# A change to a kernel

A Trainium2 kernel in raw Bass. Each change is traced through the code before it is run; then its result is given, and at the end why.

## The inputs

From the reference program:

~~~python
kernel_name = 'mk_xattn_ffn_d1_seqx_r8_2c07eb'
~~~

The reference program's inputs, by name, type and shape:

~~~text
x: float32 [16, 56, 256]
ctx_512: float32 [16, 1500, 64]
L0_xattn_Wq: float32 [256, 256]
L0_xattn_Wkv_expand: float32 [512, 64]
L0_xattn_Wout: float32 [256, 256]
L0_ffn_w_gate: float32 [1024, 256]
L0_ffn_w_up: float32 [1024, 256]
L0_ffn_w_down: float32 [256, 1024]
~~~

## The kernel

This version passes the check below. Parts that the changes do not touch are left out, as marked.

~~~python
from contextlib import ExitStack
from concourse import mybir
F32, BF16, F16 = mybir.dt.float32, mybir.dt.bfloat16, mybir.dt.float16
ALU = mybir.AluOpType
ACT = mybir.ActivationFunctionType
AX_X = mybir.AxisListType.X
P = 128
EPS = 1e-5
NEG = -3.0e38
MAGIC = 1.5 * 2.0 ** 23
CODED = MAGIC + 0x4600
NT_SLOT0 = 8
GU0 = NT_SLOT0
HT0 = GU0 + 2
DN0 = HT0 + 1
OP_SLOTS = [3, 4, 5, 6, 7, 8, 9]
AMAX_SLOTS = [4, 5, 6, 7, 8, 10, 11]
XQ_SLOTS = [5, 6, 7, 8, 10, 12, 13]
LN1_SLOTS = {-1: [1, 2], 0: [3], 1: [4], 2: [5], 3: [6]}
ABS_SLOTS = {(1, 'vector'): [0], (2, 'scalar'): [1], (3, 'scalar'): [2]}
MEAN_SLOTS = [2, 3, 4]
ROUND_SLOTS = [3, 3, 4, 4, 5, 5]
SIGN_SLOTS = [4, 4, 5, 5, 6, 6]
WARM_PRODUCTS = 9
WARM_MORE = {('wkvT', 1): 3, ('ctxT', 0): 1}
X_PARTS = [(0, 1), (1, 3), (3, 7)]
SYNC_LOADS = ['x0', 'ctx0', 'ctx1', 'x1', 'x2', 'f0', 'wo0', 'f1', 'f2']
ACT_LOADS = ['wkv0', 'ctx2', 'ctx3', 'wq0', 'tables']
K_FIRST, K_REST, K_ALL = (0, 1), (1, 4), (0, 4)
MISC_JOBS = {-1: [('wkvT', 0), ('wkvT', 1), ('ctxT', 0), ('wqT', 0), ('k', 0, K_FIRST, (0, 1)), ('xT', 0), ('q', 0, 1),
                  ('ctxT', 1)],
             0: [('k', 0, K_REST, (0,)), ('k', 1, K_ALL, (0,)), ('k', 0, K_REST, (1,)), ('k', 1, K_ALL, (1,)),
                 ('xT', 1), ('q', 1, 2), ('v', 0), ('v', 2)],
             1: [('xT', 2), ('xT', 3), ('q', 2, 4)],
             2: [('v', 1), ('v', 3)],
             3: [('woT', 0), ('xT', 4), ('xT', 5), ('q', 4, 6)],
             4: [('xT', 6)],
             5: [('q', 6, 8)]}
VECTOR_READS = [('wkvT', 1), ('ctxT', 0), ('k', 0, K_FIRST, (0, 1)), ('k', 0, K_REST, (1,)), ('k', 1, K_ALL, (1,)), ('xT', 1)]
SUB_BEHIND = {0: 2, 1: 2}
KEY_GROUPS = [[(1, 2), (2, 4)], [(0, 2), (2, 4)]]
WIDENINGS = {0: [(0, 0, 0), (0, 1, 0), (0, 0, 1), (0, 1, 1)],
             2: [(1, 0, 0), (1, 1, 0)],
             3: [(1, 0, 1), (1, 1, 1)]}
ROUNDER = [('gpsimd', 'gpsimd'), ('gpsimd', 'gpsimd'), ('gpsimd', 'gpsimd'), ('gpsimd', 'gpsimd'), ('gpsimd', 'gpsimd'),
           ('gpsimd', 'gpsimd'), ('vector', 'gpsimd')]
FINISHER = ['gpsimd', 'gpsimd', 'gpsimd', 'gpsimd', 'gpsimd', 'vector', 'vector']
def xattn_ffn(nc, x, ctx_512, wq, wkv, wout, w_gate, w_up, w_down, out):
    B, S, C = x.shape
    L = ctx_512.shape[2]
    I = w_gate.shape[0]
    HD = 16
    R = 3
    NB = 4
    NH = C // HD
    T = B * S
    NT = T // P
    HALVES = C // P
    NP = B // 2
    PJ = NP // 2
    Q = 64
    RH = Q // HD
    HV = HD + 1
    CT = 2 * 2 * S
    KT = PJ * 2 * S
    VB = 4
    NC8 = I // P
    GC = 512
    NG = I // GC
    HC = GC // P
    WN = I * C
    WF = WN // P
    PIECE = 1024
    NPIECE = WF // PIECE
    SCALE = float(HD) ** -0.5
    assert T % P == 0 and S <= Q and HALVES == 2 and NG == 2 and KT <= 512 and NT == 7 and L == Q and NP == GU0
    SLOTS = DN0 + NT
    OP_AT = {s: t for t, s in enumerate(OP_SLOTS)}
    AMAX_AT = {s: t for t, s in enumerate(AMAX_SLOTS)}
    for slots in (OP_SLOTS, AMAX_SLOTS, MEAN_SLOTS, ROUND_SLOTS, SIGN_SLOTS):
        assert slots == sorted(slots)
    assert len(OP_AT) == len(AMAX_AT) == NT
    DV = 1
    assert [t for s in sorted(LN1_SLOTS) for t in LN1_SLOTS[s]] == list(range(DV, NT)) and max(LN1_SLOTS) <= OP_SLOTS[0]
    K_JOBS = [job for s in sorted(MISC_JOBS) for job in MISC_JOBS[s] if job[0] == "k"]
    Q_JOBS = [job for s in sorted(MISC_JOBS) for job in MISC_JOBS[s] if job[0] == "q"]
    misc = {s: list(MISC_JOBS.get(s, [])) for s in range(-1, SLOTS)}
    for w in range(3):
        misc[MEAN_SLOTS[w]] += [("mean", w)]
    for t in range(NT):
        misc[XQ_SLOTS[t]] += [("xqT", t)]
    def ht_halves(t):
        return [("ht", t, 0), ("ht", t, 1)] if t == NT - 1 else [("ht", t, None)]
    misc_no = {job: n for n, job in enumerate(misc[-1])}
    for s in range(SLOTS):
        at_jobs = [("aT", s - 2)] if 0 <= s - 2 < NP - 1 else []
        tr_jobs = [("tr", s - 1, 0), ("tr", s - 1, 1)] if 0 <= s - 1 < NP else []
        op_jobs = [("op", OP_AT[s])] if s in OP_AT else []
        pv_jobs = [("pv", s - 1)] if 0 <= s - 1 < NP else []
        ht_jobs = ht_halves(s - HT0) if 0 <= s - HT0 < NT else []
        dn_jobs = [("dn", s - DN0)] if 0 <= s - DN0 < NT else []
        at_last = [("aT", NP - 1)] if s == NP else []
        for job in at_jobs + tr_jobs + misc[s] + op_jobs + pv_jobs + at_last + ht_jobs + dn_jobs:
            misc_no[job] = len(misc_no)
    def reader(job):
        return "vector" if job in VECTOR_READS else "scalar"
    with ExitStack() as ctx:
        def sb(name, shape, dt=F32):
            return ctx.enter_context(nc.sbuf_tensor(name, shape, dt))
        def sem(name):
            return ctx.enter_context(nc.semaphore(name))
# ... lines 112 to 118 left out
        xnT = sb("xnT", [P, HALVES, T])
        wqT = sb("wqT", [P, HALVES, C])
        woT = sb("woT", [P, HALVES, C])
        wkvT = sb("wkvT", [P, 2 * C])
        ctxT = sb("ctxT", [P, KT + Q - S])
        kT = sb("kT", [P, 2, HALVES, KT])
        k_wide = sb("k_wide", [P, 2, HALVES, RH, KT])
        qT = sb("qT", [P, HALVES, B, Q])
        v_wide = sb("v_wide", [P, B, NH // 2, 2 * HV])
# ... lines 128 to 136 left out
        causal = sb("causal", [P, S], BF16)
        head_mask = sb("head_mask", [P, 2 * RH])
        parity_mask = sb("parity_mask", [P, 2])
        minus_half = sb("minus_half", [P, 2])
# ... lines 141 to 163 left out
        hT = sb("hT", [P, 2, NC8, P], BF16)
        o_sb = k_wide[:, 0, 0, :, :].rearrange("p h k -> p (h k)").rearrange("p (t c) -> p t c", t=NT)
        g_sb = wf_sb[:, 0, :].rearrange("p (n i) -> p n i", n=2)
        h_int = wf_sb[:, 1, :].rearrange("p (n c i) -> p n c i", n=2, c=NG)
        SC = ctx.enter_context(nc.psum_tensor("sc", [P, 4, 512], F32))
        MI = [ctx.enter_context(nc.psum_tensor(f"bank{i}", [P, 512], F32)) for i in range(NB)]
# ... lines 170 to 183 left out
        veps_first, rstd_first, xn_first = sem("veps_first"), sem("rstd_first"), sem("xn_first")
        kw_ready = [[sem(f"kw_ready{c}{g}") for g in range(len(KEY_GROUPS[c]))] for c in range(2)]
        misc_written = sem("misc_written")
        misc_read = [sem(f"misc_read{i}") for i in range(NB)]
# ... lines 188 to 202 left out
        def rounded(t, c):
            e = ROUNDER[t][c]
            return hint_ready[e, c], sum(ROUNDER[i][c] == e for i in range(t + 1))
        def wait_read(eng, *jobs):
            for bank in range(NB):
                counts = [misc_no[j] // NB + 1 for j in jobs if misc_no[j] % NB == bank]
                if counts:
                    eng.wait_ge(misc_read[bank], max(counts))
        def misc_read_at(job):
            return misc_read[misc_no[job] % NB], misc_no[job] // NB + 1
        def finished(t):
            if FINISHER[t] == "vector":
                return misc_read_at(("dn", t))
            return o_ready, FINISHER[:t + 1].count("gpsimd")
        CONSTS = ["ident", "minus_half", "head_mask", "sel", "causal", "ident_h"]
        def const(eng, name):
            eng.wait_ge(const_ready, CONSTS.index(name) + 1)
        def x_part(t):
            return next(i for i, (a, b) in enumerate(X_PARTS) if a <= t < b)
        def widen(eng, ops, c, hf, g):
            j0, j1 = KEY_GROUPS[c][g]
            cols = slice(2 * S * j0, 2 * S * j1)
            n = 2 * S * (j1 - j0)
            const(eng, "head_mask")
            wait_read(eng, *[job for job in K_JOBS if job[1] == c and job[2][0] <= j0 < job[2][1] and hf in job[3]])
            ops.tensor_tensor(k_wide[:, c, hf, :, cols], kT[:, c, hf, None, cols].to_broadcast([P, RH, n]),
                              head_mask[:, 0:RH, None].to_broadcast([P, RH, n]),
                              ALU.mult).then_inc(kw_ready[c][g], 1)
        x_v = x.rearrange("b s c -> (b s) c").rearrange("(t p) c -> p t c", p=P)
        out_v = out.rearrange("b s c -> (b s) c").rearrange("(t p) c -> p t c", p=P)
        def round_h(eng, ops, engine, t, c):
            if ROUNDER[t][c] != engine:
                return
            eng.wait_ge(r_ready, t + 1)
            if t >= 2:
                eng.wait_ge(misc_written, misc_no[("ht", t - 2, None)] + 1)
            ops.tensor_scalar(h_int[:, t % 2, c, :], h_sb[:, t % 3, GC * c:GC * c + GC], r_tok[:, 1, t:t + 1], CODED,
                              ALU.mult, ALU.add).then_inc(hint_ready[engine, c], 1)
        block = ctx.enter_context(nc.Block())
        def load(eng, name):
            kind, i = (name[:-1], int(name[-1])) if name[-1].isdigit() else (name, 0)
            if kind == "x":
                a, b = X_PARTS[i]
                eng.dma_start(x_sb[:, a:b, :], x_v[:, a:b, :]).then_inc(x_in[i], 16)
            elif kind == "ctx":
                eng.dma_start(ctx_sb[S // 2 * i:S // 2 * i + S // 2, :, :],
                              ctx_512[i::4, 0:S, :].rearrange("b (k e) l -> k b (e l)", e=2)).then_inc(ctx_in, 16)
            elif kind == "wkv":
                eng.dma_start(wkv_sb[:, :, :], wkv.rearrange("(p o) c -> p o c", o=4)).then_inc(wkv_in, 16)
            elif kind == "wq":
                eng.dma_start(wq_sb[:, :, :], wq.rearrange("(o p) c -> p o c", p=P)).then_inc(wq_in, 16)
            elif kind == "wo":
                eng.dma_start(wo_sb[:, :, :], wout.rearrange("(o p) c -> p o c", p=P)).then_inc(wo_in, 16)
            else:
                w = (w_gate, w_up, w_down)[i]
                eng.dma_start(wf_sb[:, i, :].rearrange("p (a c) -> p a c", c=w.shape[1]),
                              w.rearrange("(a p) c -> p a c", p=P)).then_inc(wf_in[i], 16)
        def read_misc(eng, copy, job):
            n = misc_no[job]
            kind, i = job[0], job[1]
            bank = MI[n % NB]
            eng.wait_ge(misc_written, n + 1)
            if kind == "wkvT":
                last = copy(wkvT[:, :].rearrange("l (p o) -> l o p", o=4)[:, 2 * i:2 * i + 2, :],
                            bank[:, 0:2 * P].rearrange("l (o p) -> l o p", o=2))
            elif kind == "ctxT":
                last = copy(ctxT[:, KT // 2 * i:KT // 2 * i + KT // 2].rearrange("l (k e) -> l e k", e=2),
                            bank[:, 0:KT // 2].rearrange("l (e k) -> l e k", e=2))
            elif kind == "k" and job[2] == K_FIRST:
                const(eng, "head_mask")
                for hf in job[3]:
                    last = nc.vector.tensor_tensor(k_wide[:, i, hf, :, 0:2 * S],
                                                   bank[:, None, 2 * S * hf:2 * S * hf + 2 * S].to_broadcast([P, RH, 2 * S]),
                                                   head_mask[:, 0:RH, None].to_broadcast([P, RH, 2 * S]), ALU.mult)
            elif kind == "k":
                (j0, j1), hfs = job[2:]
                width = 2 * S * (j1 - j0)
                last = copy(kT[:, i, hfs[0]:hfs[-1] + 1, 2 * S * j0:2 * S * j1],
                            bank[:, 0:len(hfs) * width].rearrange("p (i k) -> p i k", i=len(hfs)))
            elif kind in ("wqT", "woT"):
                last = copy((wqT if kind == "wqT" else woT)[:, :, :],
                            bank[:, :].rearrange("p (i o) -> p i o", i=HALVES))
            elif kind == "xT":
                last = copy(xnT[:, :, P * i:P * i + P], bank[:, 0:C].rearrange("p (i o) -> p i o", i=HALVES))
            elif kind == "q":
                p0, p1 = job[1:]
                last = copy(qT[:, :, 2 * p0:2 * p1, 0:S],
                            bank[:, 0:2 * CT * (p1 - p0) // 2].rearrange("p (i b q) -> p i b q", i=HALVES, q=S), scale=SCALE)
            elif kind == "v":
                eng.wait_ge(pads_ready, 1)
                for par in range(2):
                    last = copy(v_wide[:, VB * i:VB * i + VB, :, HV * par:HV * par + HD],
                                bank[:, :].rearrange("p (b h d) -> p b h d", b=VB, d=HD),
                                scale=parity_mask[:, par:par + 1])
            elif kind == "mean":
                last = copy(w_scale[:, i:i + 1], bank[:, 0:1], bias=EPS)
            elif kind == "tr":
                if i >= 2:
                    eng.wait_ge(misc_written, misc_no[("pv", i - 2)] + 1)
                n0 = 4 * 2 * S * job[2]
                last = nc.scalar.activation(pT[:, i % 2, n0:n0 + 4 * 2 * S].rearrange("p (m b q) -> p m b q", m=4, b=2),
                                            bank[:, :].rearrange("p (m b q) -> p m b q", m=4, b=2)[:, :, :, 0:S], ACT.Exp)
            elif kind == "aT":
                last = copy(attnT[:, :, 2 * S * i:2 * S * i + 2 * S].rearrange("p i (b q) -> p i b q", b=2),
                            bank[:, 0:C].rearrange("p (i b q) -> p i b q", i=HALVES, b=2)[:, :, :, 0:S])
            elif kind == "xqT":
                codes = bank[:, :].bitcast(F16)[:, 0:C].rearrange("p (i o) -> p i o", i=HALVES)
                last = copy(xqT[:, i, :, :], codes, scale=256.0, bias=-1536.0)
            elif kind == "ht":
                if i >= 2:
                    eng.wait_ge(misc_written, misc_no[("dn", i - 2)] + 1)
                c0, c1 = (0, NC8) if job[2] is None else (HC * job[2], HC * job[2] + HC)
                codes = bank[:, :].bitcast(F16)[:, 0:P * (c1 - c0)]
                last = copy(hT[:, i % 2, c0:c1, :], codes.rearrange("p (c q) -> p c q", q=P), scale=256.0, bias=-1536.0)
            last.then_inc(misc_read[n % NB], 1)
        @block.sync
        def _(sp):
            for name in SYNC_LOADS:
                load(sp, name)
            for w in range(3):
                dst = wT[:, w, :, :, :].rearrange("p a k o -> p (a k) o") if w < 2 else \
                    wdT[:, :, :, :].rearrange("p k c o -> p (k c) o")
                sp.wait_ge(tern_ready, NPIECE * (w + 1))
                sp.dma_start_transpose(dst, tern[:, w, :]).then_inc(wt_in[w], 16)
            for t in range(NT):
                sp.wait_ge(*finished(t))
                sp.dma_start(out_v[:, t, :], o_sb[:, t, :]).then_inc(out_done, 16)
            sp.wait_ge(out_done, 16 * NT)
        @block.gpsimd
        def _(pool):
            def done(ins):
                ins.then_inc(const_ready, 1)
            def diagonal(ap, base, cols):
                return nc.gpsimd.affine_select(out=ap, in_=ap, compare_op=ALU.not_equal, fill=1.0, base=base,
                                               pattern=[[-1, cols]], channel_multiplier=1)
            own = sem("pool_chain")
            n = [0]
            def link(ins):
                n[0] += 1
                ins.then_inc(own, 1)
                pool.wait_ge(own, n[0])
            link(nc.gpsimd.memset(ident[:, :], 0.0))
            done(diagonal(ident[:, :], 0, P))
            done(nc.gpsimd.memset(minus_half[:, :], -0.5))
            link(nc.gpsimd.memset(head_mask[:, :], 1.0))
            link(nc.gpsimd.affine_select(out=head_mask[:, :], in_=head_mask[:, :], compare_op=ALU.is_ge, fill=0.0,
                                         base=0, pattern=[[-HD, 2 * RH]], channel_multiplier=1))
            link(nc.gpsimd.affine_select(out=head_mask[:, :], in_=head_mask[:, :], compare_op=ALU.is_ge, fill=0.0,
                                         base=HD - 1, pattern=[[HD, 2 * RH]], channel_multiplier=-1))
            done(nc.gpsimd.tensor_tensor(head_mask[:, 0:RH], head_mask[:, 0:RH], head_mask[:, RH:2 * RH], ALU.add))
            link(nc.gpsimd.memset(sel[:, :], 0.0))
            link(diagonal(sel[:, :], 0, Q))
# ... lines 355 to 358 left out
            done(nc.gpsimd.affine_select(out=causal[Q:, :], in_=causal[Q:, :], compare_op=ALU.is_ge, fill=NEG,
                                         base=0, pattern=[[-1, S]], channel_multiplier=1))
            const(pool, "causal")
            link(nc.gpsimd.memset(ident_h[:, :], 0.0))
            done(diagonal(ident_h[:, :], 0, P))
            def moments_to_factors(i):
                pool.wait_ge(mv_ready, i + 1)
                nc.gpsimd.tensor_scalar(veps[:, i:i + 1], mv[:, i:i + 1, 1], 1.0, EPS,
                                        ALU.mult, ALU.add).then_inc(veps_ready, 1)
                nc.gpsimd.tensor_scalar(negm[:, i:i + 1], mv[:, i:i + 1, 0], -1.0, 1.0,
                                        ALU.mult, ALU.mult).then_inc(negm_ready, 1)
            def power(i):
                pool.wait_ge(veps_ready, i + 1 - DV)
                nc.gpsimd.tensor_tensor(rstd[:, i:i + 1], veps[:, i:i + 1], minus_half[:, 0:1],
                                        ALU.pow).then_inc(rstd_ready, 1)
            def normalise(i, t, dst, ready):
                pool.wait_ge(negm_ready, i + 1 - DV)
                pool.wait_ge(rstd_ready, i + 1 - DV)
                nc.gpsimd.tensor_scalar(dst, x_sb[:, t, :], negm[:, i:i + 1], rstd[:, i:i + 1],
                                        ALU.add, ALU.mult).then_inc(ready, 1)
            def first_layer_norm(s):
                for t in LN1_SLOTS.get(s, []):
                    moments_to_factors(t)
                    power(t)
                    if t >= 4:
                        pool.wait_ge(misc_written, misc_no[("xT", t - 4)] + 1)
                    normalise(t, t, xn_sb[:, t % 4, :], xn_ready)
            for t in range(DV):
# ... lines 387 to 390 left out
            def widen_k(s):
                for c, hf, g in WIDENINGS.get(s, []):
                    widen(pool, nc.gpsimd, c, hf, g)
            def second_variance(s):
                if s in OP_AT:
                    moments_to_factors(NT + OP_AT[s])
            def second_rstd(s):
                if s in OP_AT:
                    power(NT + OP_AT[s])
            def second_layer_norm(s):
                if s in OP_AT:
                    t = OP_AT[s]
                    if t >= 2:
                        pool.wait_ge(y_amax_ready, t - 1)
                        pool.wait_ge(yint_ready, t - 1)
                    normalise(NT + t, t, y_sb[:, t % 2, :], yn_ready)
            def round_tokens(s):
                if s in AMAX_AT:
                    t = AMAX_AT[s]
                    pool.wait_ge(y_ready, t + 1)
                    if t >= 2:
                        pool.wait_ge(misc_written, misc_no[("xqT", t - 2)] + 1)
                    nc.gpsimd.tensor_scalar(y_int[:, t % 2, :], y_sb[:, t % 2, :], r_tok[:, 0, t:t + 1], CODED,
                                            ALU.mult, ALU.add).then_inc(yint_ready, 1)
            def round_weights(s):
                for i in range(3 * NPIECE):
                    if s == ROUND_SLOTS[i]:
                        w, c = divmod(i, NPIECE)
                        pool.wait_ge(w_inv_ready, w + 1)
                        piece = wf_sb[:, w, PIECE * c:PIECE * c + PIECE]
                        nc.gpsimd.tensor_scalar(piece, piece, w_inv[:, w:w + 1], MAGIC, ALU.mult,
                                                ALU.add).then_inc(w_int_ready, 1)
            def round_gated(s, c):
                t = s - GU0
                if 0 <= t < NT:
                    round_h(pool, nc.gpsimd, "gpsimd", t, c)
            def add_residual(s):
                t = s - DN0
                if 0 <= t < NT and FINISHER[t] != "vector":
                    wait_read(pool, ("dn", t))
                    nc.gpsimd.tensor_tensor(o_sb[:, t, :], o_sb[:, t, :], x_sb[:, t, :],
                                            ALU.add).then_inc(o_ready, 1)
# ... lines 433 to 449 left out
        def _(act):
            def load_tables(function):
                nc.scalar.activation(table_out[:, :], table_in[:, :], function)
            for name in ACT_LOADS:
# ... lines 454 to 456 left out
                else:
                    load(act, name)
            def copy(dst, src, scale=1.0, bias=0.0):
                return nc.scalar.activation(dst, src, ACT.Copy, scale=scale, bias=bias)
            for job in misc[-1]:
                if reader(job) == "scalar":
                    read_misc(act, copy, job)
            def read_misc_banks(s, first, last):
                jobs = [job for job in misc[s] if reader(job) == "scalar"]
                for job in jobs[first:last]:
                    read_misc(act, copy, job)
            def read_attention(u):
                if 0 <= u < NP:
                    read_misc(act, copy, ("aT", u))
            def exponentials(s):
                u = s - 1
                if 0 <= u < NP:
                    read_misc(act, copy, ("tr", u, 0))
                    read_misc(act, copy, ("tr", u, 1))
                if u == NP - 1:
                    load_tables(ACT.Silu)
            def sum_magnitudes(s):
                for w in ABS_SLOTS.get((s, "scalar"), []):
                    act.wait_ge(wf_in[w], 16)
                    nc.scalar.activation(tern[:, w, :], wf_sb[:, w, :], ACT.Abs,
                                         accum_out=asum[:, w:w + 1]).then_inc(asum_ready[w], 1)
            def ternary_signs(s):
                for i in range(3 * NPIECE):
                    if s == SIGN_SLOTS[i]:
                        act.wait_ge(w_int_ready, i + 1)
                        w, c = divmod(i, NPIECE)
                        cols = slice(PIECE * c, PIECE * c + PIECE)
                        nc.scalar.activation(tern[:, w, cols], wf_sb[:, w, cols], ACT.Sign,
                                             bias=minus_magic[:, :]).then_inc(tern_ready, 1)
            def silu_gate(s, c):
                t = s - GU0
                if 0 <= t < NT:
                    act.wait_ge(gu_scale_ready, t + 1)
                    j = 4 * t + 2 * c
                    act.wait_ge(gu_written, j + 1)
                    if t >= 2:
                        act.wait_ge(h_ready, NG * (t - 2) + c + 1)
                    nc.scalar.activation(g_sb[:, t % 2, GC * c:GC * c + GC], SC[:, j % 4, :], ACT.Silu,
                                         scale=s_out[:, 0, t:t + 1]).then_inc(silu_ready, 1)
            def read_gated(s):
                if 0 <= s - HT0 < NT:
                    read_misc(act, copy, ht_halves(s - HT0)[0])
            def scale_down_product(s):
                t = s - DN0
                if 0 <= t < NT and FINISHER[t] != "vector":
                    n = misc_no[("dn", t)]
                    act.wait_ge(misc_written, n + 1)
                    act.wait_ge(dn_scale_ready, t + 1)
                    nc.scalar.activation(o_sb[:, t, :], MI[n % NB][:, 0:C], ACT.Copy,
                                         scale=s_out[:, 2, t:t + 1]).then_inc(misc_read[n % NB], 1)
            for s in range(NT_SLOT0):
                read_attention(s - 2)
                exponentials(s)
                read_misc_banks(s, 0, None)
                ternary_signs(s)
                sum_magnitudes(s)
            for s in range(NT_SLOT0, SLOTS):
                if s == NT_SLOT0:
                    read_attention(s - 2)
                exponentials(s)
                read_misc_banks(s, 0, None)
                silu_gate(s, 0)
                if s == NT_SLOT0:
# ... lines 525 to 529 left out
        def _(dve):
            def copy(dst, src, scale=None, bias=None):
                if bias is not None:
                    return nc.vector.tensor_scalar(dst, src, 1.0 if scale is None else scale, bias, ALU.mult, ALU.add)
                if scale is not None:
                    return nc.vector.tensor_scalar(dst, src, scale, 1.0, ALU.mult, ALU.mult)
                return nc.vector.tensor_copy(dst, src)
            nc.vector.memset(table_in[:, :], 0.0).then_inc(table_in_ready, 1)
# ... lines 538 to 544 left out
            nc.vector.memset(qT[:, :, :, S:], 0.0)
            nc.vector.memset(ctxT[:, KT:], 0.0)
            nc.vector.memset(pT[:, :, NH // 2 * 2 * S:], 1.0)
            nc.vector.memset(shifted[:, :, :, S:], NEG).then_inc(pads_ready, 1)
            def ln1_moments(first, last):
                for t in range(first, last):
                    dve.wait_ge(x_in[x_part(t)], 16)
                    nc.vector.bn_stats(stats[:, t, :], x_sb[:, t, :]).then_inc(stats_ready, 1)
                for t in range(first, last):
                    dve.wait_ge(stats_ready, t + 1)
                    nc.vector.bn_aggr(mv[:, t, :], stats[:, t, :]).then_inc(mv_ready, 1)
            def scores_of(u):
                b = 2 * (u % 2)
                return SC[:, b:b + 2, 0:2 * CT].rearrange("p r (h k) -> p r h k", k=S)
            for t in range(DV):
                ln1_moments(t, t + 1)
                dve.wait_ge(mv_ready, t + 1)
                nc.vector.tensor_scalar(veps[:, t:t + 1], mv[:, t, 1:2], 1.0, EPS,
                                        ALU.mult, ALU.add).then_inc(veps_first, 1)
            for t in range(DV):
                dve.wait_ge(rstd_first, t + 1)
                nc.vector.tensor_scalar(xn_sb[:, t, :], x_sb[:, t, :], mv[:, t, 0:1], rstd[:, t:t + 1],
                                        ALU.subtract, ALU.mult).then_inc(xn_first, 1)
            for job in misc[-1]:
                if reader(job) == "vector":
                    read_misc(dve, copy, job)
            nc.vector.memset(mean_w[:, :], 1.0 / WN).then_inc(pads_ready, 1)
            for t in LN1_SLOTS[-1]:
                ln1_moments(t, t + 1)
            def read_misc_banks(s, first, last):
                jobs = [job for job in misc[s] if reader(job) == "vector"]
                for job in jobs[first:last]:
                    read_misc(dve, copy, job)
            def sum_magnitudes(s):
                for w in ABS_SLOTS.get((s, "vector"), []):
                    dve.wait_ge(wf_in[w], 16)
                    nc.vector.tensor_reduce(asum[:, w:w + 1], wf_sb[:, w, :], axis=AX_X, op=ALU.add,
                                            apply_absolute_value=True).then_inc(asum_ready[w], 1)
            def score_maxima(s):
                u = s
                if u < NP:
                    dve.wait_ge(scores_written, u + 1)
                    nc.vector.tensor_reduce(mx[:, u % R, :].rearrange("p (r h) -> p r h", r=2), scores_of(u), axis=AX_X,
                                            op=ALU.max).then_inc(max_ready, 1)
            def subtract_maxima(s):
                u = s
                if u < NP:
                    dve.wait_ge(max_ready, u + 1)
                    if u >= R:
                        dve.wait_ge(misc_written, misc_no[("tr", u - R, 1)] + 1)
                    nc.vector.tensor_tensor(shifted[:, u % R, :, 0:S].rearrange("p (r h) k -> p r h k", r=2),
                                            scores_of(u),
                                            mx[:, u % R, :].rearrange("p (r h) -> p r h", r=2)[:, :, :, None]
                                            .to_broadcast([P, 2, NH // 2, S]),
                                            ALU.subtract).then_inc(sub_ready, 1)
            def divide_by_sums(u):
                if 0 <= u < NP:
                    n = misc_no[("pv", u)]
                    sums = MI[n % NB][:, 0:NH * HV].rearrange("p (h d) -> p h d", h=NH)
                    dve.wait_ge(misc_written, n + 1)
                    nc.vector.reciprocal(rden[:, u % 2, :, None], sums[:, :, HD:HV]).then_inc(rden_ready, 1)
                    dve.wait_ge(rden_ready, u + 1)
                    if u >= 2:
                        dve.wait_ge(misc_written, misc_no[("aT", u - 2)] + 1)
                    nc.vector.tensor_tensor(attn[:, u % 2, :].rearrange("p (h d) -> p h d", h=NH), sums[:, :, 0:HD],
                                            rden[:, u % 2, :, None].to_broadcast([P, NH, HD]),
                                            ALU.mult).then_inc(misc_read[n % NB], 1)
            def first_moments(s):
                for t in LN1_SLOTS.get(s, []):
                    ln1_moments(t, t + 1)
            def add_attention(s):
                if s in OP_AT:
                    t = OP_AT[s]
                    n = misc_no[("op", t)]
                    dve.wait_ge(misc_written, n + 1)
                    nc.vector.tensor_tensor(x_sb[:, t, :], MI[n % NB][:, 0:C], x_sb[:, t, :],
                                            ALU.add).then_inc(misc_read[n % NB], 1)
            def second_stats(s):
                if s in OP_AT:
                    t = OP_AT[s]
                    wait_read(dve, ("op", t))
                    nc.vector.bn_stats(stats[:, NT + t, :], x_sb[:, t, :]).then_inc(stats_ready, 1)
            def second_moments(s):
                if s in OP_AT:
                    t = OP_AT[s]
                    dve.wait_ge(stats_ready, NT + t + 1)
                    nc.vector.bn_aggr(mv[:, NT + t, :], stats[:, NT + t, :]).then_inc(mv_ready, 1)
            def token_maxima(s):
                if s in AMAX_AT:
                    t = AMAX_AT[s]
                    dve.wait_ge(yn_ready, t + 1)
                    nc.vector.tensor_reduce(amax[:, 0, t:t + 1], y_sb[:, t % 2, :], axis=AX_X, op=ALU.max,
                                            apply_absolute_value=True).then_inc(y_amax_ready, 1)
            def token_scales(s):
                if s in AMAX_AT:
                    t = AMAX_AT[s]
                    dve.wait_ge(y_amax_ready, t + 1)
                    nc.vector.tensor_scalar(s_tok[:, 0, t:t + 1], amax[:, 0, t:t + 1], 1.0 / 127.0, EPS,
                                            ALU.mult, ALU.add).then_inc(y_scale_ready, 1)
            def invert_token_scales(s):
                if s in AMAX_AT:
                    t = AMAX_AT[s]
                    dve.wait_ge(y_scale_ready, t + 1)
                    nc.vector.reciprocal(r_tok[:, 0, t:t + 1], s_tok[:, 0, t:t + 1]).then_inc(y_ready, 1)
            def gate_up_scales(s):
                if s in AMAX_AT:
                    t = AMAX_AT[s]
                    dve.wait_ge(y_scale_ready, t + 1)
                    wait_read(dve, ("mean", 0), ("mean", 1))
                    nc.vector.tensor_tensor(s_out[:, 0:2, t], w_scale[:, 0:2], s_tok[:, 0, t:t + 1].to_broadcast([P, 2]),
                                            ALU.mult).then_inc(gu_scale_ready, 1)
            def invert_weight_scale(s):
                for w in range(3):
                    if s == MEAN_SLOTS[w]:
                        wait_read(dve, ("mean", w))
                        nc.vector.reciprocal(w_inv[:, w:w + 1], w_scale[:, w:w + 1]).then_inc(w_inv_ready, 1)
            def gate_times_up(s, c):
                t = s - GU0
                if 0 <= t < NT:
                    j = 4 * t + 2 * c + 1
                    cols = slice(GC * c, GC * c + GC)
                    dve.wait_ge(gu_written, j + 1)
                    dve.wait_ge(silu_ready, NG * t + c + 1)
                    if t >= 3:
                        dve.wait_ge(*rounded(t - 3, c))
                    nc.vector.scalar_tensor_tensor(h_sb[:, t % 3, cols], SC[:, j % 4, :], s_out[:, 1, t:t + 1],
                                                   g_sb[:, t % 2, cols], ALU.mult, ALU.mult).then_inc(h_ready, 1)
            def gated_maxima(s):
                t = s - GU0
                if 0 <= t < NT:
                    dve.wait_ge(h_ready, NG * (t + 1))
                    nc.vector.tensor_reduce(amax[:, 1, t:t + 1], h_sb[:, t % 3, :], axis=AX_X, op=ALU.max,
                                            apply_absolute_value=True).then_inc(h_amax_ready, 1)
            def gated_scales(s):
                t = s - GU0
                if 0 <= t < NT:
                    dve.wait_ge(h_amax_ready, t + 1)
                    nc.vector.tensor_scalar(s_tok[:, 1, t:t + 1], amax[:, 1, t:t + 1], 1.0 / 127.0, EPS,
                                            ALU.mult, ALU.add).then_inc(h_scale_ready, 1)
            def invert_gated_scales(s):
                t = s - GU0
                if 0 <= t < NT:
                    dve.wait_ge(h_scale_ready, t + 1)
                    nc.vector.reciprocal(r_tok[:, 1, t:t + 1], s_tok[:, 1, t:t + 1]).then_inc(r_ready, 1)
                    wait_read(dve, ("mean", 2))
                    nc.vector.tensor_tensor(s_out[:, 2, t:t + 1], s_tok[:, 1, t:t + 1], w_scale[:, 2:3],
                                            ALU.mult).then_inc(dn_scale_ready, 1)
            def round_gated(s, c):
                t = s - GU0
                if 0 <= t < NT:
                    round_h(dve, nc.vector, "vector", t, c)
            def read_last_gated(s):
                if s - HT0 == NT - 1:
                    read_misc(dve, copy, ("ht", NT - 1, 1))
            def add_down_product(s):
                t = s - DN0
                if 0 <= t < NT:
                    if FINISHER[t] != "vector":
                        return
                    n = misc_no[("dn", t)]
                    dve.wait_ge(misc_written, n + 1)
                    dve.wait_ge(dn_scale_ready, t + 1)
                    nc.vector.scalar_tensor_tensor(o_sb[:, t, :], MI[n % NB][:, 0:C], s_out[:, 2, t:t + 1],
                                                   x_sb[:, t, :], ALU.mult, ALU.add).then_inc(misc_read[n % NB], 1)
            for s in range(NT_SLOT0):
                divide_by_sums(s - 2)
# ... lines 711 to 713 left out
                subtract_maxima(s)
                read_misc_banks(s, SUB_BEHIND.get(s, 0), None)
                first_moments(s)
                sum_magnitudes(s)
# ... lines 718 to 724 left out
            for s in range(NT_SLOT0, SLOTS):
# ... lines 726 to 733 left out
                second_moments(s)
                read_misc_banks(s, 0, None)
                if s == NT_SLOT0:
                    divide_by_sums(s - 1)
# ... lines 738 to 747 left out
        def _(pe):
            def mm(*a, **k):
                return nc.tensor.matmul(*a, **k)
            def take_bank(job):
                n = misc_no[job]
                if n >= NB:
                    pe.wait_ge(misc_read[n % NB], n // NB)
                return MI[n % NB]
            def write_values(i):
                jobs = [("v", i), ("v", i + 2)]
                assert misc_no[jobs[1]] == misc_no[jobs[0]] + 1
                wait_read(pe, ("wkvT", 0), ("wkvT", 1), ("ctxT", 0), ("ctxT", 1))
                pe.wait_ge(pads_ready, 1)
                both = [take_bank(job) for job in jobs]
                wv = wkvT[:, C:2 * C].rearrange("l (h e d) -> l e h d", e=2, d=HD)
                for b in range(VB):
                    c0 = S * (VB * i + b)
                    for half in range(2):
                        rows = slice(Q * half, Q * half + Q)
                        for par in range(2):
                            last = mm(both[half][Q * par:Q * par + Q, P * b:P * b + P], ctxT[rows, c0:c0 + Q],
                                      wv[rows, par, :, :], start=True, stop=True)
                            if b == VB - 1 and par == 1:
                                last.then_inc(misc_written, 1)
            def write_misc(job):
# ... lines 773 to 777 left out
                bank = take_bank(job)
                if kind == "wkvT":
                    const(pe, "ident")
                    pe.wait_ge(wkv_in, 16)
                    for o in range(2):
                        for c in range(2):
                            last = mm(bank[Q * c:Q * c + Q, P * o:P * o + P], wkv_sb[:, 2 * i + o, :], ident[:, :],
                                      start=True, stop=True)
                elif kind == "ctxT":
                    pe.wait_ge(ctx_in, 64)
                    for e in range(2):
                        for c in range(2):
                            last = mm(bank[Q * c:Q * c + Q, 2 * S * e:2 * S * e + 2 * S],
                                      ctx_sb[:, 2 * c + i, L * e:L * e + L], ident[0:2 * S, 0:2 * S], start=True, stop=True)
                elif kind == "k":
                    rows = slice(Q * i, Q * i + Q)
                    (j0, j1), hfs = job[2:]
                    n = 2 * S * (j1 - j0)
                    wait_read(pe, ("wkvT", 0), ("wkvT", 1), ("ctxT", 0), *[("ctxT", 1)] * (j1 > 2))
                    for k, hf in enumerate(hfs):
                        last = mm(bank[:, n * k:n * k + n], wkvT[rows, P * hf:P * hf + P],
                                  ctxT[rows, 2 * S * j0:2 * S * j1], start=True, stop=True)
                elif kind in ("wqT", "woT"):
                    pe.wait_ge(wq_in if kind == "wqT" else wo_in, 16)
                    w = wq_sb if kind == "wqT" else wo_sb
                    for a in range(HALVES):
                        for o in range(HALVES):
                            last = nc.tensor.transpose(bank[:, C * a + P * o:C * a + P * o + P],
                                                       w[:, o, P * a:P * a + P], ident[:, :])
                elif kind == "xT":
                    if i < DV:
                        pe.wait_ge(xn_first, i + 1)
                    else:
                        pe.wait_ge(xn_ready, i + 1 - DV)
                    for a in range(HALVES):
                        last = nc.tensor.transpose(bank[:, P * a:P * a + P], xn_sb[:, i % 4, P * a:P * a + P],
                                                   ident[:, :])
                elif kind == "q":
                    p0, p1 = job[1:]
                    n = 2 * S * (p1 - p0)
                    t = (2 * S * p1 - 1) // P
                    wait_read(pe, ("wqT", 0), *[("xT", n) for n in range(t + 1)])
                    for o in range(HALVES):
                        for a in range(HALVES):
                            last = mm(bank[:, n * o:n * o + n], wqT[:, a, P * o:P * o + P],
                                      xnT[:, a, 2 * S * p0:2 * S * p1], start=(a == 0), stop=(a == HALVES - 1))
                elif kind == "mean":
                    pe.wait_ge(pads_ready, 2)
                    pe.wait_ge(asum_ready[i], 1)
                    last = mm(bank[:, 0:1], mean_w[:, :], asum[:, i:i + 1], start=True, stop=True)
                elif kind == "xqT":
                    pe.wait_ge(yint_ready, i + 1)
                    const(pe, "ident_h")
                    codes = y_int[:, i % 2, :].bitcast(F16)
                    for a in range(HALVES):
                        last = nc.tensor.transpose(bank[:, :].bitcast(F16)[:, P * a:P * a + P],
                                                   codes[:, 2 * P * a:2 * P * a + 2 * P:2], ident_h[:, :])
                last.then_inc(misc_written, 1)
            def scores(s):
                u = s
                if u >= NP:
                    return
                c, j = divmod(u, PJ)
                b = 2 * (u % 2)
                if u >= 2:
                    pe.wait_ge(sub_ready, u - 1)
                if u == 0:
                    const(pe, "causal")
                    pe.wait_ge(pads_ready, 1)
                wait_read(pe, *[job for job in Q_JOBS if job[1] == u])
                if u == 0:
                    wait_read(pe, ("k", 0, K_FIRST, (0, 1)))
                for g, (j0, _) in enumerate(KEY_GROUPS[c]):
                    if j0 == j:
                        pe.wait_ge(kw_ready[c][g], HALVES)
                for r in range(2):
                    rows = slice(Q * r, Q * r + Q)
                    for par in range(2):
                        out_ = SC[Q * par:Q * par + Q, b + r, 0:2 * CT].rearrange("p (h k) -> p h k", k=S)
                        mm(out_, sel[rows, :], causal[rows, None, :].to_broadcast([Q, 2 * RH, S]), start=True, stop=False)
                for hf in range(HALVES):
                    for r in range(2):
                        rows = slice(Q * r, Q * r + Q)
                        for par in range(2):
                            c0 = S * (2 * j + par)
                            out_ = SC[Q * par:Q * par + Q, b + r, CT * hf:CT * hf + CT]
                            last = mm(out_.rearrange("p (h k) -> p h k", k=S), qT[rows, hf, 2 * u + par, :],
                                      k_wide[rows, c, hf, :, c0:c0 + S], start=False, stop=(hf == HALVES - 1))
                last.then_inc(scores_written, 1)
            def transpose_scores(s):
                u = s - 1
                if 0 <= u < NP:
                    pe.wait_ge(sub_ready, u + 1)
                    for r in range(2):
                        bank = take_bank(("tr", u, r))
                        for m in range(4):
                            h0 = 2 * RH * r + 2 * m
                            last = nc.tensor.transpose(bank[:, P * m:P * m + P],
                                                       shifted[:, u % R, h0:h0 + 2, :].rearrange("p h k -> p (h k)"),
                                                       ident[:, :])
                        last.then_inc(misc_written, 1)
            def products_with_v(s):
                u = s - 1
                if 0 <= u < NP:
                    bank = take_bank(("pv", u))
                    wait_read(pe, ("tr", u, 0), ("tr", u, 1), ("v", u // 2))
                    for m in range(NH // 2):
                        r, hf, e = m // 4, m % 4 // 2, m % 2
                        jp = 4 * hf + 2 * r + e
                        for par in range(2):
                            c0 = 2 * S * m + S * par
                            last = mm(bank[Q * par:Q * par + Q, 2 * HV * jp:2 * HV * jp + 2 * HV], pT[:, u % 2, c0:c0 + Q],
                                      v_wide[:, 2 * u + par, jp, :], start=True, stop=True)
                    last.then_inc(misc_written, 1)
            def transpose_attention(u):
                if 0 <= u < NP:
                    bank = take_bank(("aT", u))
                    wait_read(pe, ("pv", u))
                    for a in range(HALVES):
                        last = nc.tensor.transpose(bank[:, P * a:P * a + P], attn[:, u % 2, P * a:P * a + P], ident[:, :])
                    last.then_inc(misc_written, 1)
            def gate_up(s, c):
                t = s - GU0
                if 0 <= t < NT:
                    for w in range(2):
                        j = 4 * t + 2 * c + w
                        if j == 0:
                            pe.wait_ge(sub_ready, NP)
                            pe.wait_ge(wt_in[0], 16)
                            pe.wait_ge(wt_in[1], 16)
                        if j >= 4:
                            pe.wait_ge((silu_ready, h_ready)[w], (j - 4) // 2 + 1)
                        if c == 0 and w == 0:
                            wait_read(pe, ("xqT", t))
                        for a in range(HALVES):
                            last = mm(SC[:, j % 4, :], xqT[:, t, a, :], wT[:, w, HC * c:HC * c + HC, a, :],
                                      start=(a == 0), stop=(a == HALVES - 1))
                        last.then_inc(gu_written, 1)
            def warm_up(n):
                for _ in range(n):
                    mm(SC[:, 3, :], warm[:, 0:P], warm[:, :], start=True, stop=True)
# ... lines 919 to 923 left out
            def misc_products(s):
                for job in misc[s]:
                    write_misc(job)
            def output_projection(s):
                if s in OP_AT:
                    t = OP_AT[s]
                    need = (P * (t + 1) - 1) // (2 * S)
                    bank = take_bank(("op", t))
                    wait_read(pe, ("woT", 0), *[("aT", u) for u in range(need + 1)])
                    for a in range(HALVES):
                        last = mm(bank[:, 0:C], attnT[:, a, P * t:P * t + P], woT[:, a, :],
                                  start=(a == 0), stop=(a == HALVES - 1))
                    last.then_inc(misc_written, 1)
# ... lines 937 to 951 left out
            def down_projection(s):
                t = s - DN0
                if 0 <= t < NT:
                    bank = take_bank(("dn", t))
                    if t == 0:
                        pe.wait_ge(wt_in[2], 16)
                    for c in range(NC8):
                        if c % HC == 0 and c // HC < len(ht_halves(t)):
                            wait_read(pe, ht_halves(t)[c // HC])
                        last = mm(bank[:, 0:C], hT[:, t % 2, c, :], wdT[:, :, c, :],
                                  start=(c == 0), stop=(c == NC8 - 1))
                    last.then_inc(misc_written, 1)
# ... lines 964 to 983 left out
_INS = ["x", "ctx_512", "L0_xattn_Wq", "L0_xattn_Wkv_expand", "L0_xattn_Wout",
        "L0_ffn_w_gate", "L0_ffn_w_up", "L0_ffn_w_down"]
_OUTS = [((16, 56, 256), "float32")]
def kernel(**inputs):
# ... lines 988 to 993 left out
    for name in _INS:
        a = _np.ascontiguousarray(inputs[name])
        arrays[f"in_{name}_dram"] = a
        args.append(nc.dram_tensor(f"in_{name}_dram", a.shape, _mybir.dt.from_np(a.dtype), kind="ExternalInput").ap())
    for i, (shape, dtype) in enumerate(_OUTS):
        dt = _mybir.dt.from_np(_np.dtype(dtype))
        args.append(nc.dram_tensor(f"out_{i}_dram", shape, dt, kind="ExternalOutput").ap())
# ... lines 1001 to 1004 left out
~~~

## The check

Each version is built for the chip and then run in the instruction-level simulator with its race detector on. The run must end, and the outputs must be finite and agree with the reference within bounds. A version can fail by a data race, a semaphore race, a deadlock, NaN or inf, wrong values, a read of memory that it has not written, or a refusal by the build. The simulator fills memory that was never written with NaN and refuses most reads of bytes that still belong to an earlier tile. The race detector takes semaphore waits and drains, with what follows from them, as order. Queue order serves between TensorE's matmuls and transposes, except in the row-tile case below; on another engine it does not order a compute instruction's write after an earlier compute instruction's read, whatever the distance. It also counts as data races, when nothing orders them, two engines on one PSUM bank and 32-partition quadrant, reads included; two matmuls from different row tiles of one tiling mode into one bank and quadrant; and two Pool instructions in which different Q7 cores both read or both write the same 16 partitions, the cores being counted from each operand's start partition. A wait on an engine's compute instruction covers its earlier compute instructions. Most reads of SBUF or PSUM bytes last written under another tensor's name are refused, padding included.

## Change 1, to the kernel above

~~~diff
--- before.py
+++ after.py
@@ -27,20 +27,12 @@
 SYNC_LOADS = ['x0', 'ctx0', 'ctx1', 'x1', 'x2', 'f0', 'wo0', 'f1', 'f2']
 ACT_LOADS = ['wkv0', 'ctx2', 'ctx3', 'wq0', 'tables']
 K_FIRST, K_REST, K_ALL = (0, 1), (1, 4), (0, 4)
-MISC_JOBS = {-1: [('wkvT', 0), ('wkvT', 1), ('ctxT', 0), ('wqT', 0), ('k', 0, K_FIRST, (0, 1)), ('xT', 0), ('q', 0, 1),
-                  ('ctxT', 1)],
-             0: [('k', 0, K_REST, (0,)), ('k', 1, K_ALL, (0,)), ('k', 0, K_REST, (1,)), ('k', 1, K_ALL, (1,)),
-                 ('xT', 1), ('q', 1, 2), ('v', 0), ('v', 2)],
-             1: [('xT', 2), ('xT', 3), ('q', 2, 4)],
-             2: [('v', 1), ('v', 3)],
-             3: [('woT', 0), ('xT', 4), ('xT', 5), ('q', 4, 6)],
-             4: [('xT', 6)],
-             5: [('q', 6, 8)]}
-VECTOR_READS = [('wkvT', 1), ('ctxT', 0), ('k', 0, K_FIRST, (0, 1)), ('k', 0, K_REST, (1,)), ('k', 1, K_ALL, (1,)), ('xT', 1)]
+MISC_JOBS = {-1: [("wkvT", 0), ("wkvT", 1), ("ctxT", 0), ("wqT", 0), ("k", 0, K_FIRST, (0, 1)), ("xT", 0), ("q", 0, 1), ("ctxT", 1)], 0: [("xT", 1), ("k", 0, K_REST, (0,)), ("k", 1, K_ALL, (0,)), ("k", 0, K_REST, (1,)), ("k", 1, K_ALL, (1,)), ("q", 1, 2), ("v", 0), ("v", 2)], 1: [("xT", 2), ("xT", 3), ("q", 2, 4)], 2: [("v", 1), ("v", 3)], 3: [("woT", 0), ("xT", 4), ("xT", 5), ("q", 4, 6)], 4: [("xT", 6)], 5: [("q", 6, 8)]}
+VECTOR_READS = [('wkvT', 1), ('ctxT', 0), ('k', 0, K_FIRST, (0, 1)),('k', 0, K_REST, (1,))]
 SUB_BEHIND = {0: 2, 1: 2}
-KEY_GROUPS = [[(1, 2), (2, 4)], [(0, 2), (2, 4)]]
-WIDENINGS = {0: [(0, 0, 0), (0, 1, 0), (0, 0, 1), (0, 1, 1)],
-             2: [(1, 0, 0), (1, 1, 0)],
+WIDE = [('k', 0, K_FIRST, (0, 1)), ('k', 0, K_REST, (0,)), ('k', 0, K_REST, (1,))]
+KEY_GROUPS = [[], [(0, 2), (2, 4)]]
+WIDENINGS = {2: [(1, 0, 0), (1, 1, 0)],
              3: [(1, 0, 1), (1, 1, 1)]}
 ROUNDER = [('gpsimd', 'gpsimd'), ('gpsimd', 'gpsimd'), ('gpsimd', 'gpsimd'), ('gpsimd', 'gpsimd'), ('gpsimd', 'gpsimd'),
            ('gpsimd', 'gpsimd'), ('vector', 'gpsimd')]
@@ -268,12 +260,20 @@
             elif kind == "ctxT":
                 last = copy(ctxT[:, KT // 2 * i:KT // 2 * i + KT // 2].rearrange("l (k e) -> l e k", e=2),
                             bank[:, 0:KT // 2].rearrange("l (e k) -> l e k", e=2))
-            elif kind == "k" and job[2] == K_FIRST:
+            elif kind == "k" and job in WIDE and reader(job) == "scalar":
                 const(eng, "head_mask")
+                (j0, j1), (hf,) = job[2:]
+                for h in range(RH):
+                    last = nc.scalar.activation(k_wide[:, i, hf, h, 2 * S * j0:2 * S * j1], bank[:, 0:2 * S * (j1 - j0)],
+                                                ACT.Copy, scale=head_mask[:, h:h + 1])
+            elif kind == "k" and job in WIDE:
+                const(eng, "head_mask")
+                (j0, j1), hfs = job[2:]
+                n = 2 * S * (j1 - j0)
                 for hf in job[3]:
-                    last = nc.vector.tensor_tensor(k_wide[:, i, hf, :, 0:2 * S],
-                                                   bank[:, None, 2 * S * hf:2 * S * hf + 2 * S].to_broadcast([P, RH, 2 * S]),
-                                                   head_mask[:, 0:RH, None].to_broadcast([P, RH, 2 * S]), ALU.mult)
+                    last = nc.vector.tensor_tensor(k_wide[:, i, hf, :, 2 * S * j0:2 * S * j1],
+                                                   bank[:, None, n * (hf - hfs[0]):n * (hf - hfs[0]) + n].to_broadcast([P, RH, n]),
+                                                   head_mask[:, 0:RH, None].to_broadcast([P, RH, n]), ALU.mult)
             elif kind == "k":
                 (j0, j1), hfs = job[2:]
                 width = 2 * S * (j1 - j0)
@@ -845,11 +845,10 @@
                     const(pe, "causal")
                     pe.wait_ge(pads_ready, 1)
                 wait_read(pe, *[job for job in Q_JOBS if job[1] == u])
-                if u == 0:
-                    wait_read(pe, ("k", 0, K_FIRST, (0, 1)))
+                wait_read(pe, *[job for job in WIDE if job[1] == c and job[2][0] <= j < job[2][1]])
                 for g, (j0, _) in enumerate(KEY_GROUPS[c]):
                     if j0 == j:
-                        pe.wait_ge(kw_ready[c][g], HALVES)
+                        pe.wait_ge(kw_ready[c][g], sum(cg == (c, g) for ws in WIDENINGS.values() for cg in [(w[0], w[2]) for w in ws]))
                 for r in range(2):
                     rows = slice(Q * r, Q * r + Q)
                     for par in range(2):
~~~

### Trace

**Step 1. The diff, hunk by hunk.**
- `MISC_JOBS`: `("xT", 1)` moves to the head of slot 0. This renumbers slot 0 in `misc_no` and so changes its `MI` banks.
- `VECTOR_READS`: `('k', 1, K_ALL, (1,))` and `('xT', 1)` go to ScalarE.
- `WIDE` is new. `KEY_GROUPS[0]` becomes empty and the slot 0 widenings on Pool go away (`kT[:, 0]`, `kw_ready[0]`).
- `read_misc`: a ScalarE branch and a generalised VectorE branch write `k_wide` straight from the bank.
- `scores`: it waits for the `WIDE` reads through `misc_read`, and the `kw_ready` threshold is now computed.

**Step 2. Numbers.** S=56, 2S=112, KT=448, RH=4, NB=4. Slot -1 has eight jobs: wkvT0=0, wkvT1=1, ctxT0=2, wqT=3, k first=4, xT0=5, q(0,1)=6, ctxT1=7. Slot 0 follows: xT1=8, k0 rest (0,)=9, k1 all (0,)=10, k0 rest (1,)=11, k1 all (1,)=12, q(1,2)=13, v0=14, v2=15. The banks are n % 4, so jobs 3, 7, 11 and 15 use bank 3 and jobs 0, 4, 8 and 12 use bank 0. The two v jobs stay consecutive, so the assert `misc_no[jobs[1]] == misc_no[jobs[0]] + 1` holds.

**Step 3. Does the early xT1 starve?** PE waits `xn_ready >= 1`. Pool produces it from VectorE's moments of tile 1, which come after VectorE's slot -1 reads (jobs 1, 2, 4). PE writes all of those before slot 0. There is no cycle here. The job is now read by ScalarE, whose `copy` takes PSUM to SBUF legally.

**Step 4. `KEY_GROUPS` and `kw_ready`.** `kw_ready[0]` is an empty list and the loop over `KEY_GROUPS[0]` makes no trip. For c=1, g=0 the sum finds (1,0,0) and (1,1,0), giving 2; for g=1 it also gives 2. These equal the old HALVES. Removing slot 0's `widen` removes its waits on `head_mask` and the k reads. The readers now call `const(eng, "head_mask")`, and PE calls `wait_read` on `WIDE`: j=0 selects the first job, j=1, 2, 3 select jobs 9 and 11, and c=1 selects none.

**Step 5. The ScalarE branch, job 9.** `(j0, j1), (hf,) = job[2:]` gives (1, 4) and 0. For h=0..3 it writes `k_wide[:, 0, 0, h, 112:448]` from `bank[:, 0:336]`. Both sides are 336 wide, and PE wrote columns 0 to 335 on 128 partitions. A [P,1] scale with Copy is legal, since the ScalarE page allows per-partition pointer operands. This branch leaves `n` alone, so the final increment goes to `misc_read[9 % 4]`, bank 1, as it should.

**Step 6. The VectorE branch, shapes.** For k first, hfs=(0,1) and the width is 112, so the bank offsets are 0 and 112, as before. For job 11, hfs=(1,) and the width is 336, so the offset is 336*(1-1)=0. The destination `k_wide[:, 0, 1, :, 112:448]` matches. One input is in PSUM and one in SBUF, which is within the limit of one tensor input from PSUM.

**Step 7. The VectorE branch, name `n`.** `read_misc` opens with `n = misc_no[job]`, and the bank and `eng.wait_ge(misc_written, n + 1)` are taken from it. The new branch then executes `n = 2 * S * (j1 - j0)`. The shared tail is `last.then_inc(misc_read[n % NB], 1)`. Which semaphore does it raise?
- k first (no. 4): n becomes 112, and 112 % 4 = 0. The right one is 4 % 4 = 0, so this is correct by coincidence.
- k rest (1,) (no. 11): n becomes 336, and 336 % 4 = 0. The right one is 11 % 4 = 3. The increment lands on `misc_read[0]` and `misc_read[3]` gets none.

The old branch did not assign `n`, and the plain k branch uses `width`.

**Step 8. Consequence on bank 3.** `misc_read[3]` is raised by the read of wqT (1) and the read of ctxT1 (2). Job 11 should raise it to 3 but does not. `write_values(0)` runs `both = [take_bank(job) for job in jobs]`. For v2, n=15, so PE waits `misc_read[3] >= 15 // 4 = 3`. The next increment of that semaphore would be the read of job 15 itself, which waits `misc_written >= 16`, and PE has not written it. Independently, `scores(1)` calls `wait_read` on job 11, that is `misc_read[3] >= 11 // 4 + 1 = 3`. Whichever of the two PE reaches first, PE is an in-order queue and stops there. No other printed instruction raises `misc_read[3]` ahead of it, because every later raise follows a later PE write to bank 3. ScalarE then waits for `misc_written`, VectorE for scores or banks, Pool for moments or reads, and sync for the pieces that never come.

**Step 9. Consequence on bank 0.** `misc_read[0]` gets an extra raise. PE takes bank 0 for job 12 with `misc_read[0] >= 3`, meant for ScalarE's read of job 8. VectorE's misplaced raise after job 11 could also meet it, as PE's write of job 11 does not wait for the read of job 8. That would be a semaphore race, with a possible overwrite of bank 0 behind it. Whether it is open depends on where VectorE reads job 11 relative to `score_maxima(0)` and where PE issues `scores(0)`. If PE issued `scores(0)` after its misc products and VectorE read behind the maxima, the misplaced raise would follow PE's wait. Those calling lines (711 to 713 and PE's slot loop) are left out, so this race is possible but not established. In the ordinary timing, ScalarE's raise comes first and PE continues.

**Step 10. Remaining places.** `SUB_BEHIND[0] = 2` with one vector job in slot 0 puts that job in front of the subtraction and leaves an empty tail. `kT[:, 1]` is still written by jobs 10 and 12 before `widen` reads it, under `wait_read`. `o_sb` aliases `k_wide[:, 0, 0]`, but its writes come many slots later. `write_misc` is partly left out; its k branch is printed whole and its v work is in `write_values`.

**Step 11. Weighing.** The stuck wait on `misc_read[3] >= 3` is certain on every schedule, from `n` being overwritten with 336. The double source on `misc_read[0]` comes a little earlier in time but rests on unseen call order and on how the detector treats it. The forecast is a hang: PE stops in slot 0 at the v products, or at the latest at `scores(1)`, and the run never ends. A semaphore race report is the main alternative.

Verdict before the run: it deadlocks (chance of passing: 2 in 100).

### Result

The version failed with a semaphore race.

~~~text
SemaphoreRace: DVE (I-623) increments semaphore 132:misc_read0 from 3 to 4 and is not ordered after PE (I-1053)'s wait for it >= 3, which can be met by Activation (I-347) (incremented it to 3) and also by this update: on hardware the wait may pass after either.
~~~

## Trying a fix

Steps 7 and 9 found this: DVE's I-623 is job 11's raise, sent to misc_read0 by `n` = 336. Activation's I-347 is job 8's, and PE's wait for 3 guards or reads job 8. The repair keeps `n` as the job number; only this branch overwrites it.

~~~diff
--- before.py
+++ after.py
@@ -270,9 +270,9 @@
                 const(eng, "head_mask")
                 (j0, j1), hfs = job[2:]
-                n = 2 * S * (j1 - j0)
+                width = 2 * S * (j1 - j0)
                 for hf in job[3]:
                     last = nc.vector.tensor_tensor(k_wide[:, i, hf, :, 2 * S * j0:2 * S * j1],
-                                                   bank[:, None, n * (hf - hfs[0]):n * (hf - hfs[0]) + n].to_broadcast([P, RH, n]),
-                                                   head_mask[:, 0:RH, None].to_broadcast([P, RH, n]), ALU.mult)
+                                                   bank[:, None, width * (hf - hfs[0]):width * (hf - hfs[0]) + width].to_broadcast([P, RH, width]),
+                                                   head_mask[:, 0:RH, None].to_broadcast([P, RH, width]), ALU.mult)
             elif kind == "k":
                 (j0, j1), hfs = job[2:]
~~~

With `width` in the branch, `n` stays 4 and 11, so the raises go to `misc_read[0]` and `misc_read[3]`. Bank 3 then reaches 3 before PE writes job 15, and only Activation's read of job 8 brings bank 0 to 3. No operand changes. The remaining risk is a fault hidden behind the first one, in the moved `xT` job or in order that the removed Pool widenings supplied; the printed waits show none. Chance of passing: 90 in 100.

The patched version passed the check.

The run confirms that keeping `n` as the job number is enough: no race was reported and the run ended. The patched version was not run on a chip. The patch cures the fault in the generalised branch, adds no wait and gives up no part of the change. The printed lines of `read_misc` rebind `n` nowhere else. The patch is a single hunk, and that hunk is one rename.

## Why change 1 failed

The deciding rule is that of a wait for at least a count: an increment that it did not count is safe when ordered after the wait, or after the increments that the wait counted. VectorE's raise for job 11 is ordered after neither, since PE writes job 11 before the waits for 3 and without waiting for the read of job 8.

The missing raise has its own rule: a wait whose last increment nobody issues never ends.

Before the change no branch of `read_misc` assigned `n`: the old `K_FIRST` branch spelled its widths out and the plain k branch used `width`, so each raise went to its own bank's semaphore.

By the code a chip would be harmed: PE could overwrite bank 0 before `xT` 1 is read, and `misc_read[3]` stays at 2, so PE's wait for 3 never ends (not run).

The trace in hindsight. Steps 7 and 8 found the wrong semaphore index, and their counts hold. Steps 9 and 11 misjudged the outcome. Step 9 called the race "possible but not established" because the order around `scores(0)` is left out, and step 11 ranked the hang first as "certain on every schedule", although it noted that the race comes earlier.

The benign order in step 9 was not tested against step 8's own finding. If `scores(0)` came after all of slot 0's misc products, PE would already be stuck at job 15, and a VectorE read placed behind the maxima would never raise anything. If `scores(0)` came before them, that read would not be ordered after PE's wait for job 12. A read ahead of the maxima is unordered too. PE also meets the two waits for `misc_read[0]` >= 3, for job 12 and for `q(1,2)`, before the stuck one, so once the stray raise occurs a race is met first.

The second fault, the missing raise of `misc_read[3]`, is gone from the patched version as well: VectorE still reads job 11 and now raises index 3.

To carry over. When a branch is generalised inside a function with a shared tail, check that it rebinds no name the tail still uses. If the name picks a semaphore, check both sides: on the semaphore that wrongly gains a raise, whether that raise is ordered after neither the wait nor the increments the wait counted; on the one that loses it, whether a wait can still be met.
